# Gated convolution and tanh-recurrence block with quantised feed-forward and layer norms

A Trainium2 kernel in raw Bass, and a series of changes to it. Each change is traced through the code, then its result is given.

The sequence is cut into 16 chunks of 64 steps for 8 batch rows, and every engine runs 17 rounds (calls of `rnd`, except that the tensor engine's first round is written out), so that the front half of chunk `c` (projection, convolution, recurrence, gate) overlaps the back half of chunk `c - 1` (layer norms and feed-forward). The tensor engine multiplies mostly fp16 high and low parts into eight PSUM banks: four hold running outputs and four are work banks. The scalar engine evacuates PSUM and runs tanh and SiLU, the vector engine does the convolution, statistics and gating, and Pool supplies low parts, biases and `rstd`. Buffers such as `x1`, `veps`, `mv` and `conv_acc` are single-copy and reused every round. Order between engines comes only from semaphores, which count upward over the whole kernel; `wait` turns a chunk index, a per-chunk count and an offset into a threshold.

## The inputs

The reference program's inputs, by name, type and shape:

~~~text
L0_attn_x: float32 [8, 1024, 512]
L0_attn_W_in: float32 [512, 2048]
L0_attn_b_in: float32 [2048]
L0_attn_conv_w: float32 [1024, 1, 4]
L0_attn_conv_b: float32 [1024]
L0_attn_A: float32 [1024, 16]
L0_attn_C: float32 [1024, 16]
L0_attn_Dp: float32 [1024]
L0_attn_W_out: float32 [1024, 512]
L0_attn_b_out: float32 [512]
L0_ffn_ln_gamma: float32 [512]
L0_ffn_ln_beta: float32 [512]
L0_ffn_fc1_q: int32 [512, 2048]
L0_ffn_fc1_scales: float32 [4, 2048]
L0_ffn_fc1_bias: float32 [2048]
L0_ffn_fc2_q: int32 [2048, 512]
L0_ffn_fc2_scales: float32 [16, 512]
L0_ffn_fc2_bias: float32 [512]
~~~

## The kernel

This version passes the check below.

~~~python
from contextlib import ExitStack
import concourse.bass as bass
from concourse import mybir
F32 = mybir.dt.float32
F16 = mybir.dt.float16
I32 = mybir.dt.int32
ALU = mybir.AluOpType
ACT = mybir.ActivationFunctionType
P = 128
B, L, D = 8, 1024, 512
E, NS, KC = 1024, 16, 4
F, G = 2048, 128
T = 64
TOK = B * T
CHUNKS = L // T
TT = TOK // P
KD, KE, KF = D // P, E // P, F // P
PAD = KC - 1
W_SCALE = 64.0
C_SCALE = 16.0
GATE_SCALE = 2.0 * C_SCALE
EPS = 1e-5
COL_BIN = 0
COL_CW = COL_BIN + 2 * KE
COL_CB = COL_CW + KE * KC
COL_DP = COL_CB + KE
COL_GAM = COL_DP + KE
COL_BET = COL_GAM + KD
COL_B1 = COL_BET + KD
COL_S1 = COL_B1 + KF
NPAR = COL_S1 + KF * KD
STEP_U = 5
STEP_SEL = 6
STEP_CHAIN = 6
CHAIN_STEPS = 10
STEP_H = KF
LAG = 2
def chain_range(s):
    per = -(-T // CHAIN_STEPS)
    a = min(T, max(0, s - STEP_CHAIN) * per)
    return a, min(T, a + per) if STEP_CHAIN <= s < STEP_CHAIN + CHAIN_STEPS else a
def seq_block_kernel(nc, xT_d, x_d, win_d, wout_d, q1_d, q2_d, s2_d, par_d, bout_d, b2_d, a_d, ct_d,
                     selu_d, selh_d, ident_d, out_d):
    ctx = ExitStack()
    with ctx:
        def sb(name, shape, dt):
            return ctx.enter_context(nc.sbuf_tensor(name, shape, dt))
        def sem(name):
            return ctx.enter_context(nc.semaphore(name))
        win = sb("win", [P, 2, KD, 2 * E], F16)
        wout = sb("wout", [P, 2, KE, D], F16)
        q1 = sb("q1", [P, KD, F], F16)
        w2 = sb("w2", [P, 2, KF, D], F16)
        a_sb = sb("a_sb", [P, KE, 32], F32)
        ct3 = sb("ct3", [3 * NS, E], F16)
        ct_raw = sb("ct_raw", [3 * NS, E], F32)
        selu = sb("selu", [P, B, P], F32)
        selh = sb("selh", [P, 2, B, 3 * NS], F16)
        ident = sb("ident", [P, P], F32)
        par = sb("par", [P, NPAR], F32)
        bz_half = sb("bz_half", [P, KE], F32)
        dp_sc = sb("dp_sc", [P, KE], F32)
        bout = sb("bout", [P, D], F32)
        b2h = sb("b2h", [P, D], F32)
        neg_half = sb("neg_half", [P, TT], F32)
        xT_raw = sb("xT_raw", [P, KD, TOK], F32)
        xT = sb("xT", [P, 2, KD, TOK], F16)
        xres = sb("xres", [P, TT, D], F32)
        xp = sb("xp", [P, KE, B, PAD + T], F32)
        conv_acc = sb("conv_acc", [P, B, T], F32)
        u_part = sb("u_part", [P, TOK], F32)
        u_sb = sb("u_sb", [P, T], F32)
        h_sb = sb("h_sb", [P, 1 + T], F32)
        h_hi = sb("h_hi", [P, T], F16)
        h_lo = sb("h_lo", [P, T], F16)
        h3 = sb("h3", [3 * NS, TOK], F16)
        x1 = sb("x1", [P, TT, D], F32)
        nrm = sb("nrm", [P, TT, D], F32)
        nT = sb("nT", [P, 2, KD, TOK], F16)
        stats = sb("stats", [P, 3, TT, 6], F32)
        mv = sb("mv", [P, 3, TT, 2], F32)
        veps = sb("veps", [P, 3, TT], F32)
        rstd = sb("rstd", [P, 3, TT], F32)
        fa = sb("fa", [P, 2, TOK], F32)
        ft = sb("ft", [P, 2, TOK], F32)
        fy = sb("fy", [P, 2, TOK], F32)
        ring = sb("ring", [P, 4, 2, TOK], F16)
        bank = [ctx.enter_context(nc.psum_tensor(f"bank{n}", [P, 512], F32)) for n in range(8)]
        acc_bank, work = bank[0:4], bank[4:8]
        s_par = sem("params_loaded")
        s_const = sem("consts_loaded")
        s_stage = [sem(f"stage_loaded{n}") for n in range(2)]
        s_scl = sem("scales_loaded")
        s_wconv = sem("weights_converted")
        s_wconv_hi = sem("weights_hi_part")
        s_w1 = sem("fc1_converted")
        s_deq = sem("fc2_dequant_step")
        s_setup = sem("setup_done")
        s_pool0 = sem("pool_setup")
        s_ct = sem("ct_step")
        s_xraw = sem("xT_loaded")
        s_xres_in = sem("x_loaded")
        s_xhi = sem("xT_hi")
        s_xlo = sem("xT_lo_dve")
        s_xlo2 = sem("xT_lo_pool")
        s_xp_ps = sem("xp_psum")
        s_xp = sem("xp_ready")
        s_conv = sem("conv_step")
        s_u_ps = sem("u_part_psum")
        s_upart = sem("u_part_ready")
        s_U_ps = sem("u_psum")
        s_u = sem("u_ready")
        s_h = sem("h_step")
        s_hhi = sem("h_hi")
        s_hlo = sem("h_lo")
        s_h_ps = sem("h3_psum")
        s_h3 = sem("h3_ready")
        s_z_ps = sem("z_psum")
        s_th = sem("gate_tanh")
        s_c_ps = sem("ch_psum")
        s_v = sem("v_ready")
        s_y = sem("y_ready")
        s_yhi = sem("y_hi")
        s_ylo = sem("y_lo")
        s_ok = sem("out_proj_step")
        s_o_ps = sem("out_proj_psum")
        s_xb = sem("x_plus_bias")
        s_r = sem("residual_sum")
        s_st = [sem(f"ln{n}_stats") for n in range(3)]
        s_mv = [sem(f"ln{n}_meanvar") for n in range(3)]
        s_ve = [sem(f"ln{n}_vareps") for n in range(3)]
        s_rs = [sem(f"ln{n}_rstd") for n in range(3)]
        s_x1 = sem("x1_ready")
        s_n = sem("norm_ready")
        s_x1b = sem("x1_plus_bias")
        s_nt_ps = sem("normT_psum")
        s_nt = sem("normT_ready")
        s_nhi = sem("normT_hi")
        s_nlo = sem("normT_lo")
        s_p_ps = sem("fc1_group_psum")
        s_a0 = sem("fc1_group0")
        s_acc = sem("fc1_groups")
        s_silu = sem("silu_ready")
        s_ahi = sem("act_hi")
        s_alo = sem("act_lo")
        s_fk = sem("fc2_step")
        s_z2 = sem("fc2_psum")
        s_r2 = sem("residual2_sum")
        s_on = sem("out_ready")
        s_out = sem("out_stored")
        stage = [x1[:, :, :].rearrange("p a b -> p (a b)"), nrm[:, :, :].rearrange("p a b -> p (a b)")]
        scales = fa[:, :, :].rearrange("p a b -> p (a b)")
        def wait(eng, s, chunk, per, n):
            v = chunk * per + n
            if isinstance(v, int) and v <= 0:
                return
            eng.wait_ge(s, v)
        def col(c):
            return par[:, c:c + 1]
        def heads(ap):
            return ap.rearrange("p (b t) -> p b t", b=B)
        PIECES = [("win_x", 0), ("win_x", 1), ("win_z", 0), ("win_z", 1), ("wout", 0), ("wout", 1)] \
            + [("w1", g) for g in range(KD)] + [("w2", g) for g in range(4)]
        N_EARLY = 6
        def stage_src(kind, n):
            if kind == "win_x":
                return win_d[:, 2 * n:2 * n + 2, 0:E]
            if kind == "win_z":
                return win_d[:, 2 * n:2 * n + 2, E:2 * E]
            if kind == "wout":
                return wout_d[:, 4 * n:4 * n + 4, :]
            if kind == "w1":
                return q1_d[:, n, :]
            return q2_d[:, 4 * n:4 * n + 4, :]
        def stage_free(eng, n):
            m = n - 2
            if m < 0:
                return
            kind, k = PIECES[m]
            if kind == "w1":
                eng.wait_ge(s_w1, k + 1)
            elif kind == "w2":
                eng.wait_ge(s_deq, 6 * (k + 1))
            else:
                eng.wait_ge(s_wconv, m + 1)
        block = ctx.enter_context(nc.Block())
        @block.sync
        def _(sp):
            def load_xT(c):
                sp.dma_start(xT_raw[:, :, :], xT_d[c]).then_inc(s_xraw, 16)
            def load_x(c):
                sp.dma_start(xres[:, :, :], x_d[c]).then_inc(s_xres_in, 16)
            def load_piece(n):
                kind, k = PIECES[n]
                stage_free(sp, n)
                dst = stage[n % 2]
                if kind in ("w1", "w2"):
                    dst = dst.bitcast(I32)
                src = stage_src(kind, k)
                if kind != "w1":
                    dst = dst.rearrange("p (a b) -> p a b", a=src.shape[1])
                sp.dma_start(dst, src).then_inc(s_stage[n % 2], 16)
            sp.dma_start(par[:, :], par_d).then_inc(s_par, 16)
            load_piece(0)
            load_xT(0)
            load_piece(1)
            for dst, src in ((a_sb[:, :, :], a_d), (selu[:, :, :], selu_d), (selh[:, :, :, :], selh_d),
                             (ct_raw[:, :], ct_d), (ident[:, :], ident_d), (bout[:, :], bout_d), (b2h[:, :], b2_d)):
                sp.dma_start(dst, src).then_inc(s_const, 16)
            load_x(0)
            for n in range(2, len(PIECES)):
                load_piece(n)
                if PIECES[n][0] == "w2":
                    for half in range(2):
                        g = 4 * PIECES[n][1] + 2 * half
                        if g > 0:
                            sp.wait_ge(s_deq, 3 * (g // 2 - 1) + 1)
                        sp.dma_start(scales, s2_d[g * D:(g + 2) * D].partition_broadcast(P)).then_inc(s_scl, 16)
            def rnd(c, front, back, more):
                if more:
                    wait(sp, s_xhi, c, 4, 4)
                    wait(sp, s_xlo, c, 2, 2)
                    wait(sp, s_xlo2, c, 2, 2)
                    load_xT(c + 1)
                if back:
                    if front:
                        wait(sp, s_r, c - 1, 4, 4)
                        load_x(c)
                    wait(sp, s_on, c - 1, 4, 4)
                    sp.dma_start(out_d[c - 1], x1[:, :, :]).then_inc(s_out, 16)
            rnd(0, True, False, True)
            with sp.Fori(1, CHUNKS - 1) as c:
                rnd(c, True, True, True)
            rnd(CHUNKS - 1, True, True, False)
            rnd(CHUNKS, False, True, False)
            sp.wait_ge(s_out, 16 * CHUNKS)
        @block.scalar
        def _(act):
            def x_hi(c, k):
                if k == 0:
                    wait(act, s_xraw, c, 16, 16)
                    wait(act, s_z_ps, c - 1, 8, 8)
                nc.scalar.activation(xT[:, 0, k, :], xT_raw[:, k, :], ACT.Copy).then_inc(s_xhi, 1)
            def xp_evac(c, e):
                wait(act, s_xp_ps, c, 8, e + 1)
                wait(act, s_v, c - 1, 8, e + 1)
                nc.scalar.activation(xp[:, e, :, PAD:PAD + T], heads(work[e % 2][:, :]), ACT.Identity,
                                     bias=col(COL_BIN + e), scale=1.0 / W_SCALE).then_inc(s_xp, 1)
            def nT_evac(c, k):
                wait(act, s_nt_ps, c, 4, k + 1)
                if k >= 2:
                    wait(act, s_nlo, c, 4, k - 1)
                    wait(act, s_nhi, c, 4, k - 1)
                else:
                    wait(act, s_y, c, 8, 7 + k)
                nc.scalar.activation(ft[:, k % 2, :], work[2 + k % 2][:, :], ACT.Identity,
                                     bias=col(COL_BET + k), scale=col(COL_GAM + k)).then_inc(s_nt, 1)
            def fc1_first(c, s):
                wait(act, s_p_ps, c, 4 * KF, 4 * s + 1)
                if s >= 2:
                    wait(act, s_silu, c, KF, s - 1)
                nc.scalar.activation(fa[:, s % 2, :], work[0][:, :], ACT.Identity,
                                     bias=col(COL_B1 + s), scale=col(COL_S1 + KD * s)).then_inc(s_a0, 1)
            def silu(c, s):
                wait(act, s_acc, c, 3 * KF, 3 * s + 3)
                if s >= 2:
                    wait(act, s_alo, c, KF, s - 1)
                    wait(act, s_ahi, c, KF, s - 1)
                else:
                    wait(act, s_ylo, c, 8, 7 + s)
                    wait(act, s_yhi, c, 8, 7 + s)
                nc.scalar.activation(fy[:, s % 2, :], fa[:, s % 2, :], ACT.Silu).then_inc(s_silu, 1)
            def u_part_evac(c):
                wait(act, s_u_ps, c, 1, 1)
                nc.scalar.activation(u_part[:, :], work[3][:, :], ACT.Copy).then_inc(s_upart, 1)
            def u_evac(c):
                wait(act, s_U_ps, c, 1, 1)
                wait(act, s_h, c, T + 1, 0)
                nc.scalar.activation(u_sb[:, :], work[3][:, 0:T], ACT.Copy).then_inc(s_u, 1)
            def carry(c):
                wait(act, s_h, c, T + 1, 0)
                wait(act, s_hlo, c - 1, 1, 1)
                wait(act, s_hhi, c - 1, 1, 1)
                nc.scalar.activation(h_sb[:, 0:1], h_sb[:, T:T + 1], ACT.Copy).then_inc(s_h, 1)
            def h_step(c, t):
                if t == 0:
                    wait(act, s_u, c, 1, 1)
                wait(act, s_h, c, T + 1, t + 1)
                nc.scalar.activation(h_sb[:, t + 1:t + 2], h_sb[:, t:t + 1], ACT.Tanh,
                                     bias=u_sb[:, t:t + 1]).then_inc(s_h, 1)
            def h3_evac(c):
                wait(act, s_h_ps, c, 1, 1)
                wait(act, s_c_ps, c - 1, 8, 8)
                nc.scalar.activation(h3[:, :], work[3][0:3 * NS, :], ACT.Copy).then_inc(s_h3, 1)
            def gate_tanh(c, e):
                wait(act, s_z_ps, c, 8, e + 1)
                if e >= 2:
                    wait(act, s_y, c, 8, e - 1)
                else:
                    wait(act, s_nlo, c - 1, 4, 3 + e)
                    wait(act, s_nhi, c - 1, 4, 3 + e)
                nc.scalar.activation(ft[:, e % 2, :], work[e % 2][:, :], ACT.Tanh,
                                     bias=bz_half[:, e:e + 1], scale=0.5 / W_SCALE).then_inc(s_th, 1)
            def rnd(c, front, back, more):
                if front:
                    for e in range(KE):
                        xp_evac(c, e)
                if back:
                    for k in range(KD):
                        nT_evac(c - 1, k)
                for s in range(KF + LAG):
                    if front and s == STEP_U:
                        u_part_evac(c)
                    if front and s == STEP_SEL:
                        carry(c)
                        u_evac(c)
                    if front and s == STEP_H:
                        h3_evac(c)
                    if back and s < KF:
                        fc1_first(c - 1, s)
                    a, z = chain_range(s) if front else (0, 0)
                    half = a + (z - a) // 2
                    for t in range(a, half):
                        h_step(c, t)
                    if back and 1 <= s <= KF:
                        silu(c - 1, s - 1)
                    for t in range(half, z):
                        h_step(c, t)
                if front:
                    for e in range(KE):
                        gate_tanh(c, e)
                if more:
                    for k in range(KD):
                        x_hi(c + 1, k)
            nc.scalar.preload_act_table_set("silu_and_others")
            for k in range(KD):
                x_hi(0, k)
            act.wait_ge(s_par, 16)
            act.wait_ge(s_setup, 4)
            rnd(0, True, False, True)
            with act.Fori(1, CHUNKS - 1) as c:
                rnd(c, True, True, True)
            rnd(CHUNKS - 1, True, True, False)
            rnd(CHUNKS, False, True, False)
        @block.vector
        def _(dve):
            n_conv = [0]
            n_ct = [0]
            def ct_link(ins):
                n_ct[0] += 1
                ins.then_inc(s_ct, 1)
            def setup():
                dve.wait_ge(s_par, 16)
                nc.vector.tensor_scalar(bz_half[:, :], par[:, COL_BIN + KE:COL_BIN + 2 * KE], 0.5, None,
                                        ALU.mult).then_inc(s_setup, 1)
                nc.vector.memset(xp[:, :, :, 0:PAD], 0.0).then_inc(s_setup, 1)
                nc.vector.memset(h_sb[:, T:T + 1], 0.0).then_inc(s_setup, 1)
                nc.vector.tensor_scalar(dp_sc[:, :], par[:, COL_DP:COL_DP + KE], C_SCALE, None,
                                        ALU.mult).then_inc(s_setup, 1)
            def setup_ct():
                dve.wait_ge(s_const, 16 * 7)
                ct_link(nc.vector.tensor_scalar(ct3[:, :], ct_raw[:, :], C_SCALE, None, ALU.mult))
                dve.wait_ge(s_ct, 1)
                lo = slice(2 * NS, 3 * NS)
                ct_link(nc.vector.scalar_tensor_tensor(ct3[lo, :], ct_raw[lo, :], C_SCALE, ct3[lo, :],
                                                       ALU.mult, ALU.subtract))
            def split_piece(n):
                kind, k = PIECES[n]
                dve.wait_ge(s_stage[n % 2], 16 * (n // 2 + 1))
                if kind == "wout":
                    hi, lo = (wout[:, q, 4 * k:4 * k + 4, :] for q in range(2))
                    raw = stage[n % 2].rearrange("p (a b) -> p a b", a=4)
                else:
                    at = 0 if kind == "win_x" else E
                    hi, lo = (win[:, q, 2 * k:2 * k + 2, at:at + E] for q in range(2))
                    raw = stage[n % 2].rearrange("p (a b) -> p a b", a=2)
                n_conv[0] += 1
                nc.vector.tensor_scalar(hi, raw, W_SCALE, None, ALU.mult).then_inc(s_wconv_hi, 1)
                dve.wait_ge(s_wconv_hi, n_conv[0])
                nc.vector.scalar_tensor_tensor(lo, raw, W_SCALE, hi, ALU.mult, ALU.subtract)\
                    .then_inc(s_wconv, 1)
            def dequant_piece(n):
                k = PIECES[n][1]
                raw = stage[n % 2]
                dve.wait_ge(s_stage[n % 2], 16 * (n // 2 + 1))
                for half in range(2):
                    m = 2 * k + half
                    w = raw[:, half * 2 * D:(half + 1) * 2 * D]
                    dve.wait_ge(s_scl, 16 * (m + 1))
                    nc.vector.scalar_tensor_tensor(w, w.bitcast(I32), -128.0, scales, ALU.add, ALU.mult)\
                        .then_inc(s_deq, 1)
                    dve.wait_ge(s_deq, 3 * m + 1)
                    w = w.rearrange("p (a b) -> p a b", a=2)
                    hi, lo = (w2[:, q, 2 * m:2 * m + 2, :] for q in range(2))
                    nc.vector.tensor_scalar(hi, w, W_SCALE, None, ALU.mult).then_inc(s_deq, 1)
                    dve.wait_ge(s_deq, 3 * m + 2)
                    nc.vector.scalar_tensor_tensor(lo, w, W_SCALE, hi, ALU.mult, ALU.subtract)\
                        .then_inc(s_deq, 1)
            def x_lo(c, k):
                wait(dve, s_xhi, c, 4, k + 1)
                nc.vector.tensor_tensor(xT[:, 1, k, :], xT_raw[:, k, :], xT[:, 0, k, :], ALU.subtract)\
                    .then_inc(s_xlo, 1)
            def conv(c, e):
                x, per = xp[:, e], 5 * KE
                wait(dve, s_xp, c, 8, e + 1)
                wait(dve, s_conv, c, per, 5 * e)
                nc.vector.tensor_scalar(conv_acc[:, :, :], x[:, :, 0:T], col(COL_CW + KC * e), col(COL_CB + e),
                                        ALU.mult, ALU.add).then_inc(s_conv, 1)
                for j in range(1, KC - 1):
                    wait(dve, s_conv, c, per, 5 * e + j)
                    nc.vector.scalar_tensor_tensor(conv_acc[:, :, :], x[:, :, j:j + T], col(COL_CW + KC * e + j),
                                                   conv_acc[:, :, :], ALU.mult, ALU.add).then_inc(s_conv, 1)
                wait(dve, s_conv, c, per, 5 * e + 3)
                nc.vector.tensor_copy(x[:, :, 0:PAD], x[:, :, T:T + PAD]).then_inc(s_conv, 1)
                wait(dve, s_conv, c, per, 5 * e + 4)
                nc.vector.scalar_tensor_tensor(x[:, :, PAD:PAD + T], x[:, :, PAD:PAD + T],
                                               col(COL_CW + KC * e + PAD), conv_acc[:, :, :],
                                               ALU.mult, ALU.add).then_inc(s_conv, 1)
            def ln_stats(c, n, src_sem, t):
                wait(dve, src_sem, c, 4, t + 1)
                nc.vector.bn_stats(stats[:, n, t, :], x1[:, t, :]).then_inc(s_st[n], 1)
            def ln_mv(c, n, t):
                dve.wait_ge(s_setup, 4)
                wait(dve, s_st[n], c, 4, t + 1)
                nc.vector.bn_aggr(mv[:, n, t, :], stats[:, n, t, :]).then_inc(s_mv[n], 1)
            def ln_vareps(c, n):
                wait(dve, s_mv[n], c, 4, 4)
                nc.vector.tensor_scalar(veps[:, n, :], mv[:, n, :, 1], EPS, None, ALU.add).then_inc(s_ve[n], 1)
            def ln_apply(c, n, t, dst, done):
                wait(dve, s_rs[n], c, 1, 1)
                nc.vector.tensor_scalar(dst[:, t, :], x1[:, t, :], mv[:, n, t, 0:1], rstd[:, n, t:t + 1],
                                        ALU.subtract, ALU.mult).then_inc(done, 1)
            def residual(c, t):
                wait(dve, s_o_ps, c, 4, t + 1)
                wait(dve, s_xb, c, 4, t + 1)
                wait(dve, s_out, c - 1, 16, 16)
                nc.vector.scalar_tensor_tensor(x1[:, t, :], acc_bank[t][:, :], 1.0 / (GATE_SCALE * W_SCALE),
                                               xres[:, t, :], ALU.mult, ALU.add).then_inc(s_r, 1)
            def residual2(c, t):
                wait(dve, s_z2, c, 4, t + 1)
                wait(dve, s_x1b, c, 4, t + 1)
                nc.vector.scalar_tensor_tensor(x1[:, t, :], acc_bank[t][:, :], 0.5 / W_SCALE,
                                               x1[:, t, :], ALU.mult, ALU.add).then_inc(s_r2, 1)
            def nT_parts(c, k):
                wait(dve, s_nt, c, 4, k + 1)
                if k == 0:
                    wait(dve, s_p_ps, c - 1, 4 * KF, 4 * KF)
                nc.vector.tensor_copy(nT[:, 0, k, :], ft[:, k % 2, :]).then_inc(s_nhi, 1)
                wait(dve, s_nhi, c, 4, k + 1)
                nc.vector.tensor_tensor(nT[:, 1, k, :], ft[:, k % 2, :], nT[:, 0, k, :], ALU.subtract)\
                    .then_inc(s_nlo, 1)
            def fc1_groups(c, s):
                for g in range(1, KD):
                    wait(dve, s_p_ps, c, 4 * KF, 4 * s + g + 1)
                    if g == 1:
                        wait(dve, s_a0, c, KF, s + 1)
                    else:
                        wait(dve, s_acc, c, 3 * KF, 3 * s + g - 1)
                    nc.vector.scalar_tensor_tensor(fa[:, s % 2, :], work[g][:, :], col(COL_S1 + KD * s + g),
                                                   fa[:, s % 2, :], ALU.mult, ALU.add).then_inc(s_acc, 1)
            def act_hi(c, s):
                wait(dve, s_silu, c, KF, s + 1)
                if s >= 4:
                    wait(dve, s_fk, c, KF - 1, s - 3)
                else:
                    if s == 3:
                        wait(dve, s_o_ps, c, 4, 4)
                    else:
                        wait(dve, s_ok, c, KE - 1, 5 + s)
                nc.vector.tensor_copy(ring[:, s % 4, 0, :], fy[:, s % 2, :]).then_inc(s_ahi, 1)
            def h_parts(c):
                wait(dve, s_h, c, T + 1, T + 1)
                wait(dve, s_h_ps, c - 1, 1, 1)
                nc.vector.tensor_copy(h_hi[:, :], h_sb[:, 1:T + 1]).then_inc(s_hhi, 1)
                wait(dve, s_hhi, c, 1, 1)
                nc.vector.tensor_tensor(h_lo[:, :], h_sb[:, 1:T + 1], h_hi[:, :], ALU.subtract).then_inc(s_hlo, 1)
            def gate(c, e):
                wait(dve, s_conv, c, 5 * KE, 5 * (e + 1))
                wait(dve, s_c_ps, c, 8, e + 1)
                if e >= 2:
                    wait(dve, s_ylo, c, 8, e - 1)
                    wait(dve, s_yhi, c, 8, e - 1)
                else:
                    wait(dve, s_alo, c - 1, KF, KF - 1 + e)
                    wait(dve, s_ahi, c - 1, KF, KF - 1 + e)
                y = fy[:, e % 2, :]
                nc.vector.scalar_tensor_tensor(heads(y), xp[:, e, :, PAD:PAD + T], dp_sc[:, e:e + 1],
                                               heads(work[2 + e % 2][:, :]), ALU.mult, ALU.add).then_inc(s_v, 1)
                wait(dve, s_v, c, 8, e + 1)
                wait(dve, s_th, c, 8, e + 1)
                nc.vector.scalar_tensor_tensor(y, ft[:, e % 2, :], 1.0, y, ALU.add, ALU.mult).then_inc(s_y, 1)
                wait(dve, s_y, c, 8, e + 1)
                if e >= 4:
                    wait(dve, s_ok, c, KE - 1, e - 3)
                elif e == 3:
                    wait(dve, s_z2, c - 1, 4, 4)
                else:
                    wait(dve, s_fk, c - 1, KF - 1, KF - 3 + e)
                nc.vector.tensor_copy(ring[:, e % 4, 0, :], y).then_inc(s_yhi, 1)
            def rnd(c, front, back, more):
                j = c - 1
                if back:
                    for t in range(TT):
                        residual(j, t)
                    for t in range(TT):
                        ln_stats(j, 0, s_r, t)
                    for t in range(TT):
                        ln_mv(j, 0, t)
                    ln_vareps(j, 0)
                if front:
                    conv(c, 0)
                if back:
                    for t in range(TT):
                        ln_apply(j, 0, t, x1, s_x1)
                    for t in range(TT):
                        ln_stats(j, 1, s_x1, t)
                    for t in range(TT):
                        ln_mv(j, 1, t)
                    ln_vareps(j, 1)
                if front:
                    conv(c, 1)
                if back:
                    for t in range(TT):
                        ln_apply(j, 1, t, nrm, s_n)
                if front:
                    conv(c, 2)
                    conv(c, 3)
                if back:
                    for k in range(KD):
                        nT_parts(j, k)
                for s in range(KF + LAG):
                    if back and s < KF:
                        fc1_groups(j, s)
                    if front and s == STEP_H:
                        h_parts(c)
                    if back and 1 <= s <= KF:
                        act_hi(j, s - 1)
                    if front and s < 4:
                        conv(c, 4 + s)
                if not back:
                    for n in range(len(PIECES)):
                        if PIECES[n][0] == "w2":
                            dequant_piece(n)
                if back:
                    for t in range(TT):
                        residual2(j, t)
                    for t in range(TT):
                        ln_stats(j, 2, s_r2, t)
                    for t in range(TT):
                        ln_mv(j, 2, t)
                    ln_vareps(j, 2)
                if front:
                    for e in range(KE):
                        if back and e == 1:
                            for t in range(TT):
                                ln_apply(j, 2, t, x1, s_on)
                        gate(c, e)
                elif back:
                    for t in range(TT):
                        ln_apply(j, 2, t, x1, s_on)
                if more:
                    for k in (0, 2):
                        x_lo(c + 1, k)
            setup()
            for n in range(2):
                split_piece(n)
            for k in (0, 2):
                x_lo(0, k)
            for n in range(2, N_EARLY):
                split_piece(n)
            setup_ct()
            rnd(0, True, False, True)
            with dve.Fori(1, CHUNKS - 1) as c:
                rnd(c, True, True, True)
            rnd(CHUNKS - 1, True, True, False)
            rnd(CHUNKS, False, True, False)
        @block.gpsimd
        def _(pool):
            def x_lo(c, k):
                wait(pool, s_xhi, c, 4, k + 1)
                nc.gpsimd.tensor_tensor(xT[:, 1, k, :], xT_raw[:, k, :], xT[:, 0, k, :], ALU.subtract)\
                    .then_inc(s_xlo2, 1)
            def x_bias(c, t):
                if t == 0:
                    wait(pool, s_xres_in, c, 16, 16)
                nc.gpsimd.tensor_tensor(xres[:, t, :], xres[:, t, :], bout[:, :], ALU.add).then_inc(s_xb, 1)
            def ln_rstd(c, n):
                wait(pool, s_ve[n], c, 1, 1)
                nc.gpsimd.tensor_tensor(rstd[:, n, :], veps[:, n, :], neg_half[:, :], ALU.pow)\
                    .then_inc(s_rs[n], 1)
            def x1_bias(c, t):
                wait(pool, s_n, c, 4, t + 1)
                nc.gpsimd.tensor_tensor(x1[:, t, :], x1[:, t, :], b2h[:, :], ALU.add).then_inc(s_x1b, 1)
            def act_lo(c, s):
                wait(pool, s_ahi, c, KF, s + 1)
                nc.gpsimd.tensor_tensor(ring[:, s % 4, 1, :], fy[:, s % 2, :], ring[:, s % 4, 0, :],
                                        ALU.subtract).then_inc(s_alo, 1)
            def y_lo(c, e):
                wait(pool, s_yhi, c, 8, e + 1)
                nc.gpsimd.tensor_tensor(ring[:, e % 4, 1, :], fy[:, e % 2, :], ring[:, e % 4, 0, :],
                                        ALU.subtract).then_inc(s_ylo, 1)
            def rnd(c, front, back, more):
                j = c - 1
                if back:
                    ln_rstd(j, 0)
                    ln_rstd(j, 1)
                if not back:
                    for t in range(TT):
                        x_bias(c, t)
                    for n in range(len(PIECES)):
                        kind, g = PIECES[n]
                        if kind == "w1":
                            pool.wait_ge(s_stage[n % 2], 16 * (n // 2 + 1))
                            nc.gpsimd.tensor_scalar(q1[:, g, :], stage[n % 2].bitcast(I32), -128.0, 1.0,
                                                    ALU.add, ALU.mult).then_inc(s_w1, 1)
                for s in range(1, KF + 1):
                    if back:
                        act_lo(j, s - 1)
                        if s <= TT:
                            x1_bias(j, s - 1)
                        if front and TT < s <= 2 * TT:
                            x_bias(c, s - 1 - TT)
                if back:
                    ln_rstd(j, 2)
                if front:
                    for e in range(KE):
                        y_lo(c, e)
                if more:
                    for k in (1, 3):
                        x_lo(c + 1, k)
            nc.gpsimd.memset(neg_half[:, :], -0.5).then_inc(s_pool0, 1)
            for k in (1, 3):
                x_lo(0, k)
            pool.wait_ge(s_const, 16 * 7)
            nc.gpsimd.tensor_scalar(b2h[:, :], b2h[:, :], 0.5, 0.0, ALU.mult, ALU.add).then_inc(s_pool0, 1)
            pool.wait_ge(s_pool0, 2)
            rnd(0, True, False, True)
            with pool.Fori(1, CHUNKS - 1) as c:
                rnd(c, True, True, True)
            rnd(CHUNKS - 1, True, True, False)
            rnd(CHUNKS, False, True, False)
        @block.tensor
        def _(pe):
            def three(out, lhs_hi, lhs_lo, rhs_hi, rhs_lo, start, stop):
                nc.tensor.matmul(out, lhs_hi, rhs_hi, start=start, stop=False)
                nc.tensor.matmul(out, lhs_hi, rhs_lo, start=False, stop=False)
                return nc.tensor.matmul(out, lhs_lo, rhs_hi, start=False, stop=stop)
            def in_proj(out, e):
                w = slice(e * P, (e + 1) * P)
                for k in range(KD):
                    mm = three(out, win[:, 0, k, w], win[:, 1, k, w], xT[:, 0, k, :], xT[:, 1, k, :],
                               k == 0, k == KD - 1)
                return mm
            def x_proj(c, e):
                if e == 0:
                    wait(pe, s_xhi, c, 4, 4)
                    wait(pe, s_xlo, c, 2, 2)
                    wait(pe, s_xlo2, c, 2, 2)
                if e < 2:
                    wait(pe, s_th, c - 1, 8, 7 + e)
                else:
                    wait(pe, s_xp, c, 8, e - 1)
                in_proj(work[e % 2][:, :], e).then_inc(s_xp_ps, 1)
            def norm_T(c, k):
                if k == 0:
                    wait(pe, s_n, c, 4, 4)
                if k < 2:
                    wait(pe, s_v, c, 8, 7 + k)
                else:
                    wait(pe, s_nt, c, 4, k - 1)
                for t in range(TT):
                    mm = nc.tensor.transpose(work[2 + k % 2][:, t * P:(t + 1) * P], nrm[:, t, k * P:(k + 1) * P],
                                             ident[:, :])
                mm.then_inc(s_nt_ps, 1)
            def fc1(c, s, front):
                for g in range(KD):
                    if s == 0:
                        wait(pe, s_nhi, c, 4, g + 1)
                        wait(pe, s_nlo, c, 4, g + 1)
                        if g < 2:
                            if front:
                                wait(pe, s_xp, c + 1, 8, 7 + g)
                            else:
                                wait(pe, s_th, c, 8, 7 + g)
                        else:
                            wait(pe, s_nt, c, 4, g + 1)
                    elif g == 0:
                        wait(pe, s_a0, c, KF, s)
                    else:
                        wait(pe, s_acc, c, 3 * KF, 3 * (s - 1) + g)
                    if front and g == 3 and s == STEP_U:
                        wait(pe, s_upart, c + 1, 1, 1)
                    if front and g == 3 and s == STEP_SEL:
                        wait(pe, s_u, c + 1, 1, 1)
                    w = q1[:, g, s * P:(s + 1) * P]
                    nc.tensor.matmul(work[g][:, :], w, nT[:, 0, g, :], start=True, stop=False)
                    nc.tensor.matmul(work[g][:, :], w, nT[:, 1, g, :], start=False, stop=True).then_inc(s_p_ps, 1)
            def fc2(c, s):
                if s == 0:
                    wait(pe, s_r, c, 4, 4)
                wait(pe, s_ahi, c, KF, s + 1)
                wait(pe, s_alo, c, KF, s + 1)
                for t in range(TT):
                    tok = slice(t * P, (t + 1) * P)
                    mm = three(acc_bank[t][:, :], ring[:, s % 4, 0, tok], ring[:, s % 4, 1, tok],
                               w2[:, 0, s, :], w2[:, 1, s, :], s == 0, s == KF - 1)
                    if s == KF - 1:
                        mm.then_inc(s_z2, 1)
                if s < KF - 1:
                    mm.then_inc(s_fk, 1)
            def u_proj(c, back):
                wait(pe, s_conv, c, 5 * KE, 5 * KE)
                if back:
                    wait(pe, s_acc, c - 1, 3 * KF, 3 * STEP_U)
                for e in range(KE):
                    q = 32 * (e % 4)
                    mm = nc.tensor.matmul(work[3][q:q + 32, :], a_sb[:, e, :], xp[:, e, :, PAD:PAD + T],
                                          start=e < 4, stop=e >= 4, tile_position=(0, q))
                mm.then_inc(s_u_ps, 1)
            def u_select(c, back):
                wait(pe, s_upart, c, 1, 1)
                if back:
                    wait(pe, s_acc, c - 1, 3 * KF, 3 * STEP_SEL)
                for b in range(B):
                    mm = nc.tensor.matmul(work[3][:, 0:T], selu[:, b, :], u_part[:, b * T:(b + 1) * T],
                                          start=b == 0, stop=b == B - 1)
                mm.then_inc(s_U_ps, 1)
            def h_select(c, back):
                wait(pe, s_hlo, c, 1, 1)
                wait(pe, s_hhi, c, 1, 1)
                if back:
                    wait(pe, s_acc, c - 1, 3 * KF, 3 * KF)
                for b in range(B):
                    o = work[3][0:3 * NS, b * T:(b + 1) * T]
                    nc.tensor.matmul(o, selh[:, 0, b, :], h_hi[:, :], start=b == 0, stop=False,
                                     skip_group_check=True)
                    mm = nc.tensor.matmul(o, selh[:, 1, b, :], h_lo[:, :], start=False, stop=b == B - 1,
                                          skip_group_check=True)
                mm.then_inc(s_h_ps, 1)
            def z_proj(c, e, back):
                if e >= 2:
                    wait(pe, s_th, c, 8, e - 1)
                elif back:
                    if e == 0:
                        wait(pe, s_a0, c - 1, KF, KF)
                    else:
                        wait(pe, s_acc, c - 1, 3 * KF, 3 * KF - 2)
                else:
                    wait(pe, s_xp, c, 8, 7 + e)
                in_proj(work[e % 2][:, :], KE + e).then_inc(s_z_ps, 1)
            def ch_proj(c, e, back):
                if e == 0:
                    wait(pe, s_h3, c, 1, 1)
                if e >= 2:
                    wait(pe, s_v, c, 8, e - 1)
                elif e == 0 and back:
                    wait(pe, s_acc, c - 1, 3 * KF, 3 * KF - 1)
                nc.tensor.matmul(work[2 + e % 2][:, :], ct3[:, e * P:(e + 1) * P], h3[:, :],
                                 start=True, stop=True).then_inc(s_c_ps, 1)
            def out_proj(c, k, back):
                if k == 0 and back:
                    wait(pe, s_r2, c - 1, 4, 4)
                wait(pe, s_yhi, c, 8, k + 1)
                wait(pe, s_ylo, c, 8, k + 1)
                for t in range(TT):
                    tok = slice(t * P, (t + 1) * P)
                    mm = three(acc_bank[t][:, :], ring[:, k % 4, 0, tok], ring[:, k % 4, 1, tok],
                               wout[:, 0, k, :], wout[:, 1, k, :], k == 0, k == KE - 1)
                    if k == KE - 1:
                        mm.then_inc(s_o_ps, 1)
                if k < KE - 1:
                    mm.then_inc(s_ok, 1)
            def rnd(c, front, back, more):
                if front:
                    for e in range(KE):
                        x_proj(c, e)
                if back:
                    for k in range(KD):
                        norm_T(c - 1, k)
                for s in range(KF + LAG):
                    if front and s == STEP_U:
                        u_proj(c, back)
                    if front and s == STEP_SEL:
                        u_select(c, back)
                    if front and s == STEP_H:
                        h_select(c, back)
                    if back and s < KF:
                        fc1(c - 1, s, front)
                    if back and s >= LAG:
                        fc2(c - 1, s - LAG)
                if front:
                    for e in range(KE + LAG):
                        if e < KE:
                            z_proj(c, e, back)
                            ch_proj(c, e, back)
                        if e >= LAG:
                            out_proj(c, e - LAG, back)
            pe.wait_ge(s_wconv, 2)
            pe.wait_ge(s_const, 16 * 7)
            for e in range(KE):
                x_proj(0, e)
            u_proj(0, False)
            u_select(0, False)
            h_select(0, False)
            pe.wait_ge(s_wconv, N_EARLY)
            pe.wait_ge(s_ct, 2)
            for e in range(KE + LAG):
                if e < KE:
                    z_proj(0, e, False)
                    ch_proj(0, e, False)
                if e >= LAG:
                    out_proj(0, e - LAG, False)
            pe.wait_ge(s_w1, KD)
            pe.wait_ge(s_deq, 3 * (KF // 2))
            with pe.Fori(1, CHUNKS - 1) as c:
                rnd(c, True, True, True)
            rnd(CHUNKS - 1, True, True, False)
            rnd(CHUNKS, False, True, False)
def kernel(**inputs):
    import numpy as np
    import concourse.bacc as bacc
    from concourse.bass_utils import run_bass_kernel_spmd
    v = {k: np.asarray(a) for k, a in inputs.items()}
    def rows(a, n):
        return a.reshape(n, P, -1).transpose(1, 0, 2)
    x = v["L0_attn_x"]
    xc = x.reshape(B, CHUNKS, T, D)
    x_nat = xc.transpose(1, 0, 2, 3).reshape(CHUNKS, TT, P, D).transpose(0, 2, 1, 3)
    x_tr = xc.transpose(1, 3, 0, 2).reshape(CHUNKS, KD, P, TOK).transpose(0, 2, 1, 3)
    A = v["L0_attn_A"]
    a_pad = np.concatenate([A, np.zeros((E, 32 - NS), A.dtype)], 1)
    par = np.concatenate([
        v["L0_attn_b_in"].reshape(2 * KE, P).T,
        v["L0_attn_conv_w"].reshape(KE, P, KC).transpose(1, 0, 2).reshape(P, KE * KC),
        v["L0_attn_conv_b"].reshape(KE, P).T,
        v["L0_attn_Dp"].reshape(KE, P).T,
        v["L0_ffn_ln_gamma"].reshape(KD, P).T,
        v["L0_ffn_ln_beta"].reshape(KD, P).T,
        v["L0_ffn_fc1_bias"].reshape(KF, P).T,
        v["L0_ffn_fc1_scales"].reshape(KD, KF, P).transpose(2, 1, 0).reshape(P, KF * KD),
    ], 1)
    selu = np.zeros((P, B, P), np.float32)
    selh = np.zeros((P, 2, B, 3 * NS), np.float16)
    for b in range(B):
        for n in range(NS):
            for q in range(4):
                selu[32 * q + n, b, NS * b + n] = 1.0
            selh[NS * b + n, 0, b, n] = 1.0
            selh[NS * b + n, 1, b, NS + n] = 1.0
            selh[NS * b + n, 0, b, 2 * NS + n] = 1.0
    arrays = {
        "xT": x_tr, "x": x_nat,
        "win": rows(v["L0_attn_W_in"], KD), "wout": rows(v["L0_attn_W_out"], KE),
        "q1": rows(v["L0_ffn_fc1_q"], KD), "q2": rows(v["L0_ffn_fc2_q"], KF),
        "s2": v["L0_ffn_fc2_scales"].reshape(-1), "par": par,
        "bout": np.broadcast_to(v["L0_attn_b_out"], (P, D)), "b2": np.broadcast_to(v["L0_ffn_fc2_bias"], (P, D)),
        "a": rows(a_pad, KE), "ct": np.concatenate([v["L0_attn_C"].T] * 3, 0),
        "selu": selu, "selh": selh, "ident": np.eye(P, dtype=np.float32),
    }
    nc = bacc.Bacc("TRN2", target_bir_lowering=False, num_devices=1)
    feed, args = {}, []
    for name, a in arrays.items():
        a = np.ascontiguousarray(a)
        feed[f"{name}_dram"] = a
        args.append(nc.dram_tensor(f"{name}_dram", a.shape, mybir.dt.from_np(a.dtype), kind="ExternalInput").ap())
    args.append(nc.dram_tensor("out_dram", (CHUNKS, P, TT, D), F32, kind="ExternalOutput").ap())
    seq_block_kernel(nc, *args)
    r = run_bass_kernel_spmd(nc, [feed], core_ids=[0])
    got = r.results[0]["out_dram"].reshape(CHUNKS, P, TT, D).transpose(0, 2, 1, 3).reshape(CHUNKS, B, T, D)
    return got.transpose(1, 0, 2, 3).reshape(B, L, D)
~~~

## The check

Each version is built for the chip and then run in the instruction-level simulator with its race detector on. The run must end, and the outputs must be finite and agree with the reference within bounds. A version can fail by a data race (a PSUM bank conflict among them), a semaphore race, a deadlock, NaN or inf, wrong values, a read of memory that it has not written, or a refusal by the build. The simulator fills memory that was never written with NaN and refuses most reads of bytes that still belong to an earlier tile.

## Change 1, to the kernel above

~~~diff
--- before.py
+++ after.py
@@ -475,7 +475,7 @@
                 wait(dve, s_hhi, c, 1, 1)
                 nc.vector.tensor_tensor(h_lo[:, :], h_sb[:, 1:T + 1], h_hi[:, :], ALU.subtract).then_inc(s_hlo, 1)
             def gate(c, e):
-                wait(dve, s_conv, c, 5 * KE, 5 * (e + 1))
+                wait(dve, s_conv, c, 5 * KE, 10 * (e // 2) + 9 + e % 2)
                 wait(dve, s_c_ps, c, 8, e + 1)
                 if e >= 2:
                     wait(dve, s_ylo, c, 8, e - 1)
@@ -502,7 +502,6 @@
                 if back:
                     for t in range(TT):
                         residual(j, t)
-                    for t in range(TT):
                         ln_stats(j, 0, s_r, t)
                     for t in range(TT):
                         ln_mv(j, 0, t)
~~~

The change gives `gate` a new `s_conv` threshold computed from pairs of `e`, and issues each `ln_stats(j, 0, s_r, t)` directly after `residual(j, t)`. Two things are to be checked: whether each threshold is reachable and covers the final write of `xp[:, e]` in `conv`, and whether each `bn_stats` reads `x1[:, t, :]` only after its residual has been written.

One `conv` call posts `s_conv` five times, and each of its instructions first waits for all earlier counts, so the closing write of `xp[:, e, :, PAD:PAD + T]` is increment 5(e + 1) of the chunk: 5, 10, 15, 20, 25, 30, 35, 40. The new expression `10 * (e // 2) + 9 + e % 2` gives 9, 10, 19, 20, 29, 30, 39, 40. Every value is at or above its counterpart. The largest is 40, and all eight `conv` calls, 40 increments, are issued on the vector engine before the first `gate` of the round. Each threshold is reached and covers its write.

`residual(j, t)` writes `x1[:, t, :]` and adds 1 to `s_r`. The `ln_stats` that now follows waits for 4j + t + 1. At that point exactly 4j + t + 1 residuals have been issued, so the count requires every one of them to be complete before `bn_stats` reads. The next `residual` waits on `s_o_ps`, `s_xb` and `s_out`, which the tensor engine, Pool and the output DMA post without needing these statistics. Nothing waits in a circle.

Verdict: it passes the check.

Result: the version passed the check.

## Change 2, to the kernel above

~~~diff
--- before.py
+++ after.py
@@ -585,6 +585,8 @@
                     wait(pool, s_xres_in, c, 16, 16)
                 nc.gpsimd.tensor_tensor(xres[:, t, :], xres[:, t, :], bout[:, :], ALU.add).then_inc(s_xb, 1)
             def ln_rstd(c, n):
+                wait(pool, s_mv[n], c, 4, 4)
+                nc.gpsimd.tensor_scalar(veps[:, n, :], mv[:, n, :, 1], EPS, None, ALU.add).then_inc(s_ve[n], 1)
                 wait(pool, s_ve[n], c, 1, 1)
                 nc.gpsimd.tensor_tensor(rstd[:, n, :], veps[:, n, :], neg_half[:, :], ALU.pow)\
                     .then_inc(s_rs[n], 1)
~~~

The change adds to `ln_rstd` on Pool a wait on `s_mv[n]` and a `tensor_scalar` that writes `veps` and increments `s_ve[n]`, while `ln_vareps` stays on the vector engine. Two things are to be checked: whether all writes and reads of `veps[:, n, :]` on the two engines are ordered, and whether the `s_ve[n]` thresholds match its increments in every round.

On the vector engine `ln_vareps` runs `wait(dve, s_mv[n], c, 4, 4)` and then writes `veps[:, n, :]`. On Pool `ln_rstd` now runs `wait(pool, s_mv[n], c, 4, 4)` and writes the same slice. In the first round with a back half, for n = 0, both need `s_mv[0]` at 4, and the fourth `bn_aggr` releases both. `ln_vareps` is the next Vector instruction after that `bn_aggr` and posts `s_ve[0]`, but Pool's wait on `s_ve[0]` stands behind its own `tensor_scalar`. Between that `bn_aggr` and its write the vector engine waits for nothing from Pool. Pool's write is thus ordered only after the fourth `bn_aggr`, not after `ln_vareps`: two unordered writes of `veps`, a data race.

The counts are wrong as well. `s_ve[n]` now receives two increments per chunk, while `wait(pool, s_ve[n], c, 1, 1)` asks for c + 1. For chunk 0 one of the two writes is enough to release the `pow`, and for chunk 1 the needed 2 is already there. This fault lies behind Pool's write in Pool's own order, so the clash of the two writes is met first.

Verdict: it fails with a data race.

Result: the version failed with a data race.

~~~text
RaceCondition: Single-core race (core 0)
WRITE(veps) without proper synchronization with prior op WRITE(veps) which is DVE instruction #125, but this WRITE is only synchronized with DVE instructions through #124.
Prior Instruction I-1722 : DVE TensorScalarPtr wait:S[ln0_meanvar]>=R[DVE_tmp_1695] out=[dt.float32@veps_set:[[12, 128], [1, 4]]] in=[dt.float32@mv_set+1:[[24, 128], [2, 4]], 0.00001] op0=AluOpType.add reverse0=False op1=AluOpType.bypass reverse1=False apply_transpose=False is_tensor_scalar_addr=False is_scalar_tensor_tensor=False is_tensor_tensor_scan=False negate_second_output=False  update:S[ln0_vareps]++1
[cut]
~~~

## Change 3, to the kernel above

~~~diff
--- before.py
+++ after.py
@@ -336,7 +336,7 @@
             for k in range(KD):
                 x_hi(0, k)
             act.wait_ge(s_par, 16)
-            act.wait_ge(s_setup, 4)
+            act.wait_ge(s_setup, 3)
             rnd(0, True, False, True)
             with act.Fori(1, CHUNKS - 1) as c:
                 rnd(c, True, True, True)
@@ -403,7 +403,6 @@
             def conv(c, e):
                 x, per = xp[:, e], 5 * KE
                 wait(dve, s_xp, c, 8, e + 1)
-                wait(dve, s_conv, c, per, 5 * e)
                 nc.vector.tensor_scalar(conv_acc[:, :, :], x[:, :, 0:T], col(COL_CW + KC * e), col(COL_CB + e),
                                         ALU.mult, ALU.add).then_inc(s_conv, 1)
                 for j in range(1, KC - 1):
~~~

The change lowers the scalar engine's `s_setup` wait from 4 to 3 and removes the `s_conv` wait ahead of the first instruction in `conv`. Two things are to be checked: whether the setup write of `dp_sc` is ordered before `gate` reads it, and whether the first write of `conv_acc` in each `conv` is ordered after the previous call's last read of it.

`dp_sc` is the fourth Vector instruction. The scalar engine's part in `setup` is `bz_half` and `h_sb`, written by the first and third. `gate` reads `dp_sc` on the vector engine, whose queue is strict FIFO, after `split_piece` has waited on `s_wconv_hi` for the fifth instruction. This place holds.

In round 0 there is no back half, so `conv(0, 1)` directly follows `conv(0, 0)`. The five instructions of `conv(0, 0)` bring `s_conv` to 5. The fifth reads `conv_acc` and itself waits only for 4. `conv(0, 1)` then waits for `s_xp` at 2 and overwrites `conv_acc`. That count comes from `xp_evac(0, 1)`, which waits for `s_xp_ps` at 2; its `s_v` threshold is not positive and is skipped, and `x_proj(0, 1)` does not wait on `s_conv`. The highest `s_conv` count awaited is 4, so nothing orders the write after the fifth instruction's read: a data race. Program order does not help: the Trainium skill ("VectorE: DVE Perf Modes") states that the gap after a Vector op is not a data-visibility fence, and between two Vector instructions the check counts the earlier one as complete only if a wait or an explicit drain has covered it.

Verdict: it fails with a data race.

Result: the version failed with a data race.

~~~text
RaceCondition: Single-core race (core 0)
WRITE(conv_acc) without proper synchronization with prior op READ(conv_acc) which is DVE instruction #25, but this WRITE is only synchronized with DVE instructions through #24.
Prior Instruction I-1444 : DVE TensorScalarPtr wait:S[conv_step]>=4 out=[dt.float32@xp_set+3:[[4288, 128], [67, 8], [1, 64]]] in=[dt.float32@xp_set+3:[[4288, 128], [67, 8], [1, 64]], dt.float32@par_set+19:[[152, 128], [1, 1]], dt.float32@conv_acc_set:[[512, 128], [1, 512]]] op0=AluOpType.mult reverse0=False op1=AluOpType.add reverse1=False apply_transpose=False is_tensor_scalar_addr=False is_scalar_tensor_tensor=True is_tensor_tensor_scan=False negate_second_output=False  update:S[conv_step]++1
[cut]
~~~
